# A change to a kernel

A Trainium2 kernel in raw Bass. Each change is traced through the code before it is run; then its result is given, and at the end why.

## The inputs

From the reference program:

~~~python
kernel_name = 'mk_recurrent_d1_jaxref_r8_0afde5'
~~~

The reference program's inputs, by name, type and shape:

~~~text
L0_attn_x: float32 [32, 256, 128]
L0_attn_ln1_w: float32 [128]
L0_attn_ln1_b: float32 [128]
L0_attn_ln2_w: float32 [128]
L0_attn_ln2_b: float32 [128]
L0_attn_time_decay: float32 [128]
L0_attn_time_first: float32 [128]
L0_attn_tmk: float32 [128]
L0_attn_tmv: float32 [128]
L0_attn_tmr: float32 [128]
L0_attn_att_kw: float32 [128, 128]
L0_attn_att_vw: float32 [128, 128]
L0_attn_att_rw: float32 [128, 128]
L0_attn_att_ow: float32 [128, 128]
L0_attn_f_tmk: float32 [128]
L0_attn_f_tmr: float32 [128]
L0_attn_f_kw: float32 [512, 128]
L0_attn_f_rw: float32 [128, 128]
L0_attn_f_vw: float32 [128, 512]
L0_ffn_gate_w: float32 [8, 128]
L0_ffn_shared_gate: float32 [256, 128]
L0_ffn_shared_up: float32 [256, 128]
L0_ffn_shared_down: float32 [128, 256]
L0_ffn_r_gate: float32 [8, 256, 128]
L0_ffn_r_up: float32 [8, 256, 128]
L0_ffn_r_down: float32 [8, 128, 256]
~~~

## The kernel

This version passes the check below. Parts that the changes do not touch are left out, as marked.

~~~python
import concourse.bass as bass
from concourse import mybir
from contextlib import ExitStack
BATCH, SEQ, CH = 32, 256, 128
TOKENS = BATCH * SEQ
P = 128
CHUNK = 512
BPC = CHUNK // SEQ
TPC = CHUNK // P
CHUNKS = TOKENS // CHUNK
TILES = TOKENS // P
FFN = 512
FQ = FFN // P
EXPERTS = 8
EF = 256
EQ = EF // P
GROUP = 4
GT = GROUP * TPC
XTILES = TILES + EXPERTS - 1
XROW = CH + 4
EXW = 2 * EF + EQ * CH
NOWHERE = 1 << 20
EPS = 1e-5
NEG = -1e38
NXS, NEW, NXH, NHX, AHEAD = 12, 5, 8, 3, 4
(V_G1, V_B1, V_G2, V_B2, V_DECAY, V_FIRST, V_TMK, V_TMV, V_TMR, V_FTMK, V_FTMR, V_W) = range(12)
# ... lines 27 to 59 stand in the diff
    f32, i32 = mybir.dt.float32, mybir.dt.int32
    ALU, ACT, AX = mybir.AluOpType, mybir.ActivationFunctionType, mybir.AxisListType
    xs_dram = nc.dram_tensor("tokens_by_expert", [XTILES * P, XROW], f32, kind="Internal").ap()
    routed_dram = nc.dram_tensor("routed_out", [TOKENS, CH], f32, kind="Internal").ap()
    ctx = ExitStack()
    with ctx:
        def sb(name, width, dt=f32):
            return ctx.enter_context(nc.sbuf_tensor(name, [P, width], dt))
        def sem(name):
            return ctx.enter_context(nc.semaphore(name))
        def bank(name):
            return ctx.enter_context(nc.psum_tensor(name, [P, CHUNK], f32))
        XN = sb("xn", TILES * XROW)
        XT = sb("xt", TOKENS)
        VEC = sb("vectors", 12)
        CST = sb("consts", NCST)
        ATT = sb("att", 5 * CH)
        FKW = sb("fkw", FFN)
        FVW = sb("fvw", FQ * CH)
        GW = sb("gw", EXPERTS)
        SUP = sb("sup", 2 * EF)
        SDN = sb("sdn", EQ * CH)
        PAD = sb("pad_row", XROW)
        R2 = sb("r2", TILES)
        POS = sb("pos", TILES, i32)
        ET = sb("expert_of_tile", 80, i32)
        NH = sb("minus_half", TILES)
# ... lines 87 to 94 stand in the diff
        XK, XV, XR = sb("xk", CHUNK), sb("xv", CHUNK), sb("xr", CHUNK)
# ... lines 96 to 102 left out
        X2, Z2 = sb("x2", CHUNK), sb("z2", CHUNK)
        BS2, MV2, SM2 = sb("x2_bs", TPC * 6), sb("x2_mv", TPC * 2), sb("x2_sm", 3 * TPC)
        H2 = sb("h2", BPC * (SEQ + 1))
        D2, XK2, XR2 = sb("d2", CHUNK), sb("xk2", CHUNK), sb("xr2", CHUNK)
# ... lines 107 to 127 stand in the diff
        s_pad = sem("pad_row_made")
        s_init = sem("constants_made")
        s_tok = sem("token_numbers_written")
        s_half = sem("output_weights_halved")
# ... lines 132 to 144 stand in the diff
        s_tt, s_tr = sem("tanh_d"), sem("tanh_r")
# ... lines 146 to 154 left out
        s_kv, s_u, s_s = sem("kv"), sem("u"), sem("s")
        s_sg, s_tg, s_su, s_hs = sem("sh_gate"), sem("sh_silu"), sem("sh_up"), sem("sh_h")
        s_sd, s_sh = sem("sh_down"), sem("sh_out")
        s_xs = [sem(f"xs_loaded{u}") for u in range(NXS)]
        s_ew = [sem(f"expert_weights_loaded{u}") for u in range(NEW)]
        s_xsc, s_bx, s_xh = sem("xs_scaled"), sem("x_transposed_and_down"), sem("xh_copied")
        s_gu, s_px, s_hx, s_dn = sem("gate_up"), sem("x_gated"), sem("x_h"), sem("x_down")
        s_yo = [sem(f"y_scattered{u}") for u in range(NXH)]
# ... lines 163 to 168 stand in the diff
            return VEC[:, n:n + 1]
        def tiles(ap):
            return ap.rearrange("p (j c) -> p j c", j=TPC)
# ... lines 172 to 179 left out
        def part(t, c, w):
            return t[:, c * w:(c + 1) * w]
        rows_of_xn = XN[:, :].rearrange("p (n c) -> p n c", c=XROW)
        def xn(c):
# ... lines 184 to 189 stand in the diff
        def rows(dram, c):
            return dram[c * CHUNK:(c + 1) * CHUNK, :].rearrange("(j p) c -> p j c", p=P)
        RT_CHOSEN = 4 * (CHUNKS // GROUP)
        RT_COUNTED = RT_CHOSEN + EXPERTS + 1
        RT_PLACED = RT_COUNTED + 12
# ... lines 195 to 202 stand in the diff
            else:
                eng.wait_ge(s_dn, t - 3)
        block = ctx.enter_context(nc.Block())
        def settle(eng):
            eng.sem_inc(s_settled, 1)
        @block.sync
        def _(sp):
            def load_x(c):
# ... lines 211 to 224 stand in the diff
                    sp.wait_ge(s_yo[m % NXH], 16 * (sent(m) + 1))
                sp.dma_start(XS[n % NXS][:, :], xs_dram[n * P:(n + 1) * P, :]).then_inc(s_xs[n % NXS], 16)
            def load_weights(n):
                if n >= NEW:
                    sp.wait_ge(s_dn, n - NEW + 1)
# ... lines 230 to 235 stand in the diff
                sp.wait_ge(s_sct[c], 16 * TPC)
            for n in range(NEW + AHEAD):
                load_rows(n)
            for n in range(NEW, XTILES):
# ... lines 240 to 298 stand in the diff
                if c > 0:
                    pe.wait_ge(s_d, c)
                for j in range(TPC):
                    last = nc.tensor.transpose(part(BK, j, P), part(Z1, j, P), ident)
                last.then_inc(s_z1t, 1)
            def key_value(c):
                pe.wait_ge(s_mix, 3 * c + 1)
                nc.tensor.matmul(BK[:, :], part(ATT, 0, CH), XK[:, :], start=True, stop=True).then_inc(s_k, 1)
# ... lines 307 to 314 stand in the diff
                if c > 1:
# ... lines 316 to 330 stand in the diff
            def z2_transpose(c):
# ... lines 332 to 350 left out
            def ffn_value(c):
                if c > 0:
                    pe.wait_ge(s_u, c)
                for q in range(FQ):
                    pe.wait_ge((s_kk, s_kd)[q % 2], 2 * c + 1 + q // 2)
                    for j in range(TPC):
                        last = nc.tensor.matmul(part(BO, j, CH), KK[:, q * CHUNK + j * P:q * CHUNK + (j + 1) * P],
                                                part(FVW, q, CH), start=(q + j == 0), stop=(q + j == FQ + TPC - 2))
# ... lines 359 to 395 stand in the diff
                    if n >= 2:
                        pe.wait_ge(s_hx, n - 1)
# ... lines 398 to 409 left out
                if n >= 2:
                    pe.wait_ge(s_hx, n - 1)
                    w, h = EW[(n - 2) % NEW], HX[(n - 2) % NHX]
                    for q in range(EQ):
# ... lines 414 to 427 stand in the diff
                    attention_out(i - 1)
                if P1:
                    z1_transpose(i + 1)
# ... lines 431 to 438 stand in the diff
                    z2_transpose(i - 1)
# ... lines 440 to 453 left out
                    receptance(i + 1)
# ... lines 455 to 472 stand in the diff
            for dst, src, s in ((VEC[:, 0:NVEC], vecs, s_w), (CST[:, :], cst, s_w), (GW[:, :], gate_w, s_w),
                                (ATT[:, :], att_w, s_wa), (SUP[:, :], sh_up, s_wa), (SDN[:, :], sh_dn, s_wa),
                                (FKW[:, :], f_kw, s_wa), (FVW[:, :], f_vw, s_wa)):
                act.dma_start(dst, src).then_inc(s, 16)
            def first_xn(c):
                act.wait_ge(s_nb, c + 1)
# ... lines 479 to 498 stand in the diff
                    act.wait_ge(s_mix, 3 * c)
                nc.scalar.activation(now(H1), batches(BK[:, :]), ACT.Identity, bias=vec(V_B1), scale=vec(V_G1))\
                  .then_inc(s_h1, 1)
# ... lines 502 to 542 left out
            def ffn_relu(c, q):
# ... lines 544 to 546 left out
                nc.scalar.activation(part(RK, q % 2, CHUNK), (FA, FB)[q % 2][:, :], ACT.Relu).then_inc(s_rk, 1)
            def ffn_square(c, q):
# ... lines 549 to 566 stand in the diff
                xs = XS[n % NXS]
                nc.scalar.activation(xs[:, 0:CH], xs[:, 0:CH], ACT.Identity, scale=xs[:, CH + 1:CH + 2])\
                  .then_inc(s_xsc, 1)
            def expert_slot(n):
# ... lines 571 to 581 left out
                if 0 <= n < XTILES:
                    act.wait_ge(s_gu, n + 1)
                    nc.scalar.activation(PX[n % 2][:, :], GU[n % 2][:, 0:EF], ACT.Silu).then_inc(s_px, 1)
                if 3 <= n + 4 < XTILES:
                    scale_rows(n + 4)
# ... lines 587 to 596 stand in the diff
                    elif kind == "E":
# ... lines 598 to 600 left out
            def step(i):
# ... lines 602 to 630 left out
                if C:
                    ffn_relu(i - 1, 2)
                    ffn_relu(i - 1, 3)
# ... lines 634 to 660 stand in the diff
        def _(pool):
            nc.gpsimd.memset(PAD[:, :], 0.0).then_inc(s_pad, 1)
            pool.wait_ge(s_pad, 1)
            nc.gpsimd.memset(PAD[:, CH:CH + 1].bitcast(i32), NOWHERE).then_inc(s_pad, 1)
# ... lines 665 to 670 left out
            pool.wait_ge(s_init, 4)
            def token_numbers():
                pool.wait_ge(s_w, 16 * 3)
                nc.gpsimd.tensor_copy(rows_of_xn[:, :, CH].bitcast(i32), CST[:, K_TOK:K_TOK + TILES]).then_inc(s_tok, 1)
# ... lines 675 to 696 stand in the diff
                    pool.wait_ge(s_mix, 3 * c)
# ... lines 698 to 723 left out
            def expert_slot(n):
                if n >= 2:
                    pool.wait_ge(s_xh, n + 3)
                    settle(pool)
                    nc.gpsimd.indirect_dma_start(
# ... lines 729 to 738 stand in the diff
                    scatter_rows(t)
            def step(i):
                C, T, P1 = 0 < i <= CHUNKS, i < CHUNKS, i + 1 < CHUNKS
                if C:
                    rstd_of_x2(i - 1)
                if P1:
# ... lines 745 to 769 stand in the diff
        def _(dve):
            def first_stats(c):
                dve.wait_ge(s_xi[c % 4], 16 * (c // 4 + 1))
                if c > 1:
# ... lines 774 to 784 stand in the diff
                ins.then_inc(s_rt, 1)
                dve.wait_ge(s_rt, done[0])
            E, J = EXPERTS, TILES
# ... lines 788 to 790 left out
            tot, before_me, counts, tiles_of, upto, base = rt[0], rt[1], rt[2], rt[3], rt[4], rt[5]
# ... lines 792 to 801 stand in the diff
                                             ALU.mult))
                link(nc.vector.tensor_reduce(POSF[:, a:b], cand, AX.X, ALU.max))
                nc.vector.tensor_tensor(oh_je, cand, POSF[:, a:b].unsqueeze(2).to_broadcast([P, GT, E]), ALU.is_equal)\
                  .then_inc(s_oh, 1)
            def routing_counts():
                dve.wait_ge(s_oh, CHUNKS // GROUP)
                for e in range(E):
                    link(nc.vector.tensor_tensor_scan(cum[:, e, :], CST[:, K_ONE:K_ONE + J], oh[:, e, :], 0.0,
                                                      ALU.mult, ALU.add))
# ... lines 811 to 818 stand in the diff
                link(nc.vector.tensor_tensor_scan(upto, CST[:, K_ONE:K_ONE + E], tiles_of, 0.0, ALU.mult, ALU.add))
                link(nc.vector.tensor_tensor(base, upto, tiles_of, ALU.subtract))
                link(nc.vector.tensor_scalar(base, base, float(P), -1.0, ALU.mult, ALU.add))
                link(nc.vector.tensor_tensor(base, base, before_me, ALU.add))
            def routing_rows():
                link(nc.vector.tensor_tensor(cum, cum, base.unsqueeze(2).to_broadcast([P, E, J]), ALU.add))
                link(nc.vector.tensor_tensor(cum, cum, oh, ALU.mult))
                link(nc.vector.tensor_reduce(POSF[:, :], CUM[:, :].rearrange("p (e j) -> p j e", e=E), AX.X, ALU.add))
                link(nc.vector.tensor_copy(POS[:, :], POSF[:, :]))
                X = 72
                last = CAND[0:1, 0:X * (E - 1)].rearrange("p (n e) -> p n e", e=E - 1)
                link(nc.vector.tensor_tensor(last, CST[0:1, K_TILE:K_TILE + X].unsqueeze(2).to_broadcast([1, X, E - 1]),
                                             upto[0:1, 0:E - 1].unsqueeze(1).to_broadcast([1, X, E - 1]), ALU.is_ge))
# ... lines 832 to 839 stand in the diff
                nc.vector.tensor_tensor(tiles(Z1[:, :]), xn(c), per_tile(part(R2, c, TPC)), ALU.mult)\
                  .then_inc(s_z1, 1)
# ... lines 842 to 916 left out
            def ffn_square(c, q):
# ... lines 918 to 921 left out
                nc.vector.tensor_tensor(part(KK, q, CHUNK), rk, rk, ALU.mult).then_inc(s_kd, 1)
            def make_s(c):
                dve.wait_ge(s_kv, c + 1)
# ... lines 925 to 939 stand in the diff
                    dve.wait_ge(s_px, n + 1)
                    if n >= NHX:
                        dve.wait_ge(s_dn, n - NHX + 1)
                    nc.vector.tensor_tensor(HX[n % NHX][:, :], PX[n % 2][:, :], GU[n % 2][:, EF:2 * EF], ALU.mult)\
                      .then_inc(s_hx, 1)
            def final_part(c):
# ... lines 946 to 965 stand in the diff
                    elif kind == "Z":
                        final_part(n)
            def step(i):
                C, T, P1 = 0 < i <= CHUNKS, i < CHUNKS, i + 1 < CHUNKS
# ... lines 970 to 992 stand in the diff
# ... lines 993 to 1005 left out
                if P1:
# ... lines 1007 to 1033 stand in the diff
    import numpy as np
# ... lines 1035 to 1075 left out
~~~

## The check

Each version is built for the chip and then run in the instruction-level simulator with its race detector on. The run must end, and the outputs must be finite and agree with the reference within bounds. A version can fail by a data race, a semaphore race, a deadlock, NaN or inf, wrong values, a read of memory that it has not written, or a refusal by the build. The simulator fills memory that was never written with NaN and refuses most reads of bytes that still belong to an earlier tile.

## Change 1, to the kernel above

~~~diff
--- before.py
+++ after.py
@@ -27,33 +27,40 @@
 NVEC = 11
 K_ID, K_TRI, K_ONE, K_E8, K_CAP, K_TILE, K_TOK = 0, 128, 256, 384, 392, 456, 536
 NCST = K_TOK + TILES
-EARLY, LATE = 14, 16
-E_STEP = 6
+FIRST = 4
+E_STEP, E_PLACE = 7, 4
+HELD = 3
+ADDED = 12
 def plan():
     steps = [[[] for _ in range(8)] for _ in range(CHUNKS + 2)]
-    shared = [("S", m, q) for m in range(EARLY) for q in range(2)] + [("D", EARLY - 1, 0)]
-    for k in range(8):
-        steps[0][k].append(shared.pop(0))
-    for i in range(1, E_STEP):
-        for k in (0, 2, 4, 6):
-            steps[i][k].append(shared.pop(0))
-    steps[E_STEP][0] += shared
+    def put(place, *item):
+        steps[place // 8][place % 8].append(item)
+    for c in range(FIRST, CHUNKS):
+        place = 2 * (c - FIRST)
+        for kind, lag in (("A", 0), ("B", 2), ("C", 3), ("G", 4)):
+            put(place + lag, kind, c)
+    for part, place in enumerate((4, 12, 20, 28, 29, 30, 31)):
+        put(place, "R", part)
+    shared = [("S", m, q) for m in range(CHUNKS) for q in range(2)] + [("D", CHUNKS - 1)]
+    del shared[:2]
+    for i in range(E_STEP):
+        for k in ((1, 4, 7) if i < 3 else (0, 2, 3, 5, 6)):
+            put(8 * i + k, *shared.pop(0))
+    for k, item in enumerate(shared):
+        put(8 * E_STEP + k, *item)
     slots = [("E", n) for n in range(-2, XTILES + 2)]
-    steps[E_STEP][0] += slots[:2]
+    first, places = 8 * E_STEP + E_PLACE, 8 * (CHUNKS - 1 - E_STEP) - E_PLACE
+    for slot in slots[:2]:
+        put(first, *slot)
     slots = slots[2:]
-    width = 9
     for n, slot in enumerate(slots):
-        place = n * 8 * width // len(slots)
-        steps[E_STEP + place // 8][place % 8].append(slot)
-    late = [("S", m, q) for m in range(EARLY, LATE) for q in range(2)] + [("D", LATE - 1, 0)]
-    for k, item in zip((0, 1, 2, 3, 4), late):
-        steps[CHUNKS][k].append(item)
-    for c in range(6):
-        steps[CHUNKS - 1][c + 2].append(("Z", c))
-    for c in range(6, CHUNKS - 3):
-        steps[CHUNKS][c - 6].append(("Z", c))
-    for c in range(CHUNKS - 3, CHUNKS + 1):
-        steps[CHUNKS + 1][0].append(("Z", c))
+        put(first + n * places // len(slots), *slot)
+    for c in range(7):
+        put(8 * (CHUNKS - 1) + 1 + c, "Z", c)
+    for c in range(7, 15):
+        put(8 * CHUNKS + c - 7, "Z", c)
+    put(8 * CHUNKS + 8, "Z", 15)
+    put(8 * CHUNKS + 9, "Z", 16)
     return steps
 PLAN = plan()
 def program(nc, x, vecs, cst, att_w, f_kw, f_vw, gate_w, sh_up, sh_dn, ex_w, out):
@@ -87,8 +94,9 @@
         XI = [sb(f"xi{u}", CHUNK) for u in range(4)]
         BS = [sb(f"bs{u}", TPC * 6) for u in range(2)]
         MV = sb("mv", TILES * 2)
-        NM, VE, RS, NB, V2 = (sb(n, TILES) for n in ("nm", "ve", "rs", "nb", "v2"))
-        MX, POSF = sb("mx", TILES), sb("posf", TILES)
+        VE, RS = sb("ve", 2 * TILES), sb("rs", 2 * TILES)
+        NM, NB, SD = (sb(n, TILES) for n in ("nm", "nb", "sd"))
+        MX, POSF, SC = sb("mx", TILES), sb("posf", TILES), sb("sc", TILES)
         RT = sb("rt", 8 * EXPERTS)
         Z1, D1 = sb("z1", CHUNK), sb("d1", CHUNK)
         H1 = sb("h1", BPC * (SEQ + 1))
@@ -107,21 +115,23 @@
         TF, UU = sb("tf", CHUNK), D2
         RK = sb("rk", 2 * CHUNK)
         KK = sb("kk", FQ * CHUNK)
-        CAND, OH, CUM = (KK[:, k * TILES * EXPERTS:(k + 1) * TILES * EXPERTS] for k in range(3))
         TG = [sb(f"tg{q}", CHUNK) for q in range(EQ)]
         HS = [sb(f"hs{u}", EQ * CHUNK) for u in range(2)]
         XS = [sb(f"xs{u}", XROW) for u in range(NXS)]
         EW = [sb(f"ew{u}", EXW) for u in range(NEW)]
-        XH = [sb(f"xh{u}", P + CH) for u in range(NXH)]
+        XHS = sb("xh", NXH * (P + CH))
+        XH = [XHS[:, u * (P + CH):(u + 1) * (P + CH)] for u in range(NXH)]
+        LG, CAND, OH, CUM = (XHS[:, k * TILES * EXPERTS:(k + 1) * TILES * EXPERTS] for k in range(4))
         PX = [sb(f"px{u}", EF) for u in range(2)]
         HX = [sb(f"hx{u}", EF) for u in range(NHX)]
+        SH = [EW[c][:, 0:CHUNK] for c in range(HELD)]
         RR = [EW[u][:, 0:CHUNK] for u in range(4)]
         BK, BV = bank("bank_k"), bank("bank_v")
         FA, FB = bank("bank_fa"), bank("bank_fb")
-        FBA = (FB, FA)
         BO = bank("bank_out")
         RING = [bank(f"bank_ring{u}") for u in range(3)]
         GU, BX = RING[0:2], RING[2]
+        SG, SU, BF = RING
         s_w = sem("vectors_constants_router_loaded")
         s_wa = sem("attention_and_shared_weights_loaded")
         s_fill = sem("xs_dram_filled")
@@ -132,13 +142,14 @@
         s_settled = sem("settled")
         s_xi = [sem(f"x_loaded{u}") for u in range(4)]
         s_bn, s_mv, s_nm, s_ve = sem("x_partial_stats"), sem("x_stats"), sem("x_minus_mean"), sem("x_var_eps")
-        s_rs, s_nb = sem("x_rstd"), sem("x_minus_mean_rstd")
+        s_rs, s_nb, s_ve2, s_std = sem("x_rstd"), sem("x_minus_mean_rstd"), sem("xn_var_eps"), sem("x_std")
         s_xn, s_xnt, s_xt = sem("xn_made"), sem("xn_transposed"), sem("xt_made")
-        s_v2, s_r2 = sem("xn_variance"), sem("r2")
+        s_r2, s_lgc = sem("r2"), sem("logits_kept")
         s_w0, s_w1 = sem("decay_exp"), sem("decay_negated")
         s_lg, s_rt, s_oh, s_rm = sem("logits"), sem("routing_chain"), sem("routing_side_chain"), sem("routing_prefix")
         s_sc = sem("scores_made")
         s_sct = [sem(f"rows_of_chunk{c}_scattered") for c in range(CHUNKS)]
+        s_held = sem("held_results_moved")
         s_z1, s_z1t, s_h1, s_d1, s_mix = sem("z1"), sem("z1_transposed"), sem("h1"), sem("d1"), sem("mixed")
         s_k, s_v, s_r = sem("k"), sem("v"), sem("r")
         s_pp, s_a, s_b, s_d, s_e1, s_e2 = sem("running_max"), sem("a"), sem("b"), sem("d"), sem("e1"), sem("e2")
@@ -163,6 +174,7 @@
         s_fx = [sem(f"final_x_loaded{u}") for u in range(4)]
         s_fr_in = [sem(f"final_routed_loaded{u}") for u in range(4)]
         s_fy, s_fw, s_fv, s_fo = sem("final_y"), sem("final_silu"), sem("final_gated"), sem("final_out")
+        s_pre, s_last = sem("x_copied_to_out"), sem("last_chunks_stored")
         s_out = [sem(f"out_stored{u}") for u in range(4)]
         ident = CST[:, K_ID:K_ID + P]
         def vec(n):
@@ -184,6 +196,8 @@
             return rows_of_xn[:, c * TPC:(c + 1) * TPC, 0:CH]
         def xn_tile(t):
             return XN[:, t * XROW:t * XROW + CH]
+        def halves(t, c):
+            return t[:, 2 * c * TPC:(2 * c + 1) * TPC], t[:, (2 * c + 1) * TPC:2 * (c + 1) * TPC]
         def stats(t, a, b):
             v = t[:, 2 * a:2 * b].rearrange("p (j s) -> p s j", s=2)
             return v[:, 0, :], v[:, 1, :]
@@ -195,8 +209,6 @@
         RT_DONE = RT_PLACED + 2
         def sent(n):
             return sum(1 for m in range(2, n) if m % NXH == n % NXH)
-        def ring(k):
-            return RING[k % 3]
         def transposed(eng, t):
             if t < 4:
                 eng.wait_ge(s_bx, t + 1)
@@ -211,14 +223,12 @@
                 if c >= 4:
                     sp.wait_ge(s_xn, c - 3)
                 sp.dma_start(tiles(XI[c % 4][:, :]), rows(x, c)).then_inc(s_xi[c % 4], 16)
-            for c in range(4):
+            for c in range(CHUNKS):
                 load_x(c)
-            for c in range(4, CHUNKS):
-                load_x(c)
-                if c == CHUNKS - 1:
-                    sp.wait_ge(s_pad, 2)
-                    sp.dma_start(xs_dram.rearrange("(n p) c -> p n c", p=P),
-                                 PAD[:, :].unsqueeze(1).to_broadcast([P, XTILES, XROW])).then_inc(s_fill, 16)
+            sp.wait_ge(s_pad, 2)
+            sp.dma_start(xs_dram.rearrange("(n p) c -> p n c", p=P),
+                         PAD[:, :].unsqueeze(1).to_broadcast([P, XTILES, XROW])).then_inc(s_fill, 16)
+            sp.dma_start(out[0:ADDED * CHUNK, :], x[0:ADDED * CHUNK, :]).then_inc(s_pre, 16)
             def load_rows(n):
                 if n >= NXS:
                     m = n - NXS + 2
@@ -230,6 +240,7 @@
                 e = nc.sync.value_load(ET[0:1, n:n + 1], min_val=0, max_val=EXPERTS - 1)
                 sp.dma_start(EW[n % NEW][:, :], ex_w[bass.ds(e * P, P), :]).then_inc(s_ew[n % NEW], 16)
             sp.wait_ge(s_rt, RT_DONE)
+            sp.wait_ge(s_held, HELD)
             for n in range(NEW):
                 load_weights(n)
             for c in range(CHUNKS):
@@ -240,59 +251,45 @@
                 load_weights(n)
                 if n + AHEAD < XTILES:
                     load_rows(n + AHEAD)
-            def load_final_x(c):
-                if c >= 4:
-                    sp.wait_ge(s_fo, c - 3)
-                else:
-                    sp.wait_ge(s_xn, CHUNKS)
-                sp.dma_start(tiles(XI[c % 4][:, :]), rows(x, c)).then_inc(s_fx[c % 4], 16)
             def load_final_routed(c):
                 if c >= 4:
                     sp.wait_ge(s_fy, c - 3)
                 sp.dma_start(tiles(RR[c % 4]), rows(routed_dram, c)).then_inc(s_fr_in[c % 4], 16)
             def store(c):
-                sp.wait_ge(s_fo, c + 1)
-                sp.dma_start(rows(out, c), xn(c)).then_inc(s_out[c % 4], 16)
-            for c in range(4):
-                load_final_x(c)
+                sp.wait_ge(s_fo, c - ADDED + 1)
+                sp.dma_start(rows(out, c), xn(c)).then_inc(s_last, 16)
+            sp.wait_ge(s_xn, CHUNKS)
+            for c in range(ADDED, CHUNKS):
+                sp.dma_start(tiles(XI[c % 4][:, :]), rows(x, c)).then_inc(s_fx[c % 4], 16)
             for u in range(NXH):
                 sp.wait_ge(s_yo[u], 16 * sum(1 for m in range(2, XTILES + 2) if m % NXH == u))
-            for c in range(4):
+            for c in range(CHUNKS):
                 load_final_routed(c)
-            for c in range(CHUNKS):
-                if c + 4 < CHUNKS:
-                    load_final_routed(c + 4)
-                if c > 0:
-                    store(c - 1)
-                    if c + 3 < CHUNKS:
-                        load_final_x(c + 3)
-            store(CHUNKS - 1)
+            for c in range(ADDED, CHUNKS):
+                store(c)
             for u in range(4):
-                sp.wait_ge(s_out[u], 16 * (CHUNKS // 4))
+                sp.wait_ge(s_out[u], 16 * (ADDED // 4))
+            sp.wait_ge(s_last, 16 * (CHUNKS - ADDED))
         @block.tensor
         def _(pe):
             def first_transpose(c):
                 pe.wait_ge(s_xn, c + 1)
-                if c >= 2:
-                    pe.wait_ge(s_xt, c - 1)
-                b = (BO, BV)[c % 2]
-                for j in range(TPC):
-                    last = nc.tensor.transpose(part(b, j, P), xn_tile(c * TPC + j), ident)
+                if c > 0:
+                    pe.wait_ge(s_lgc, c)
+                for j in range(TPC):
+                    last = nc.tensor.transpose(part(BF, j, P), xn_tile(c * TPC + j), ident)
                 last.then_inc(s_xnt, 1)
             def logits(c):
                 pe.wait_ge(s_xt, c + 1)
-                g = c // GROUP
-                if c % GROUP == 0 and g > 1:
-                    pe.wait_ge(s_rt, 4 * (g - 2) + 2)
-                for j in range(TPC):
-                    t = c * TPC + j
-                    last = nc.tensor.matmul(part(FBA[g % 2], t % GT, EXPERTS), part(XT, t, P), GW[:, :],
+                for j in range(TPC):
+                    last = nc.tensor.matmul(part(BF, j, EXPERTS), part(XT, c * TPC + j, P), GW[:, :],
                                             start=True, stop=True)
                 last.then_inc(s_lg, 1)
             def routing_prefix():
                 pe.wait_ge(s_rt, RT_COUNTED)
-                nc.tensor.matmul(FB[:, 0:EXPERTS], CST[:, K_TRI:K_TRI + P], RT[:, 0:EXPERTS], start=True, stop=True)
-                nc.tensor.matmul(FB[:, EXPERTS:2 * EXPERTS], CST[:, K_ONE:K_ONE + P], RT[:, 0:EXPERTS],
+                pe.wait_ge(s_lgc, CHUNKS)
+                nc.tensor.matmul(BF[:, 0:EXPERTS], CST[:, K_TRI:K_TRI + P], RT[:, 0:EXPERTS], start=True, stop=True)
+                nc.tensor.matmul(BF[:, EXPERTS:2 * EXPERTS], CST[:, K_ONE:K_ONE + P], RT[:, 0:EXPERTS],
                                  start=True, stop=True).then_inc(s_rm, 1)
             def z1_transpose(c):
                 pe.wait_ge(s_z1, c + 1)
@@ -307,8 +304,6 @@
                 pe.wait_ge(s_mix, 3 * c + 2)
                 if c > 0:
                     pe.wait_ge(s_n2, c)
-                else:
-                    pe.wait_ge(s_xt, CHUNKS)
                 nc.tensor.matmul(BV[:, :], part(ATT, 1, CH), XV[:, :], start=True, stop=True).then_inc(s_v, 1)
             def receptance(c):
                 pe.wait_ge(s_mix, 3 * c + 3)
@@ -316,15 +311,11 @@
                     pe.wait_ge(s_rk, 4 * c - 5)
                 elif c > 0:
                     pe.wait_ge(s_tr, c)
-                else:
-                    pe.wait_ge(s_rt, RT_CHOSEN - 2)
                 nc.tensor.matmul(FA[:, :], part(ATT, 2, CH), XR[:, :], start=True, stop=True).then_inc(s_r, 1)
             def attention_out(c):
                 pe.wait_ge(s_rw, c + 1)
                 if c > 0:
                     pe.wait_ge(s_rk, 4 * c)
-                else:
-                    pe.wait_ge(s_rt, RT_DONE)
                 for j in range(TPC):
                     last = nc.tensor.matmul(part(FB, j, CH), part(RW, j, P), part(ATT, 3, CH), start=True, stop=True)
                 last.then_inc(s_att, 1)
@@ -359,37 +350,33 @@
                 last.then_inc(s_kv, 1)
             def shared_down(m):
                 pe.wait_ge(s_hs, 2 * m + 2)
-                b, h = ring(5 * (m + 1) + 2), HS[m % 2]
+                pe.wait_ge(s_tg, min(2 * m + 3, 2 * CHUNKS))
+                h = HS[m % 2]
                 for j in range(TPC):
                     for q in range(EQ):
-                        last = nc.tensor.matmul(part(b, j, CH), h[:, q * CHUNK + j * P:q * CHUNK + (j + 1) * P],
+                        last = nc.tensor.matmul(part(SG, j, CH), h[:, q * CHUNK + j * P:q * CHUNK + (j + 1) * P],
                                                 part(SDN, q, CH), start=(q == 0), stop=(q == EQ - 1))
                 last.then_inc(s_sd, 1)
             def shared_part(m, q):
                 if q == 0:
-                    if m == EARLY:
-                        pe.wait_ge(s_hx, XTILES)
-                        pe.wait_ge(s_xh, XTILES + 4)
-                    if m > 1:
-                        pe.wait_ge(s_sh, m - 1)
-                    elif m == 0:
-                        pe.wait_ge(s_xt, 1)
-                else:
-                    pe.wait_ge(s_tg, 2 * m + 1)
-                nc.tensor.matmul(ring(5 * m + 3 * q)[:, :], part(SUP, q, P), part(XT, m, CHUNK), start=True, stop=True)\
+                    pe.wait_ge(s_xt, m + 1)
+                if m + q > 0:
+                    pe.wait_ge(s_tg, 2 * m + q)
+                if m > 0 and q == 1:
+                    pe.wait_ge(s_sh, m)
+                nc.tensor.matmul(SG[:, :], part(SUP, q, P), part(XT, m, CHUNK), start=True, stop=True)\
                   .then_inc(s_sg, 1)
-                if q == 1:
-                    pe.wait_ge(s_hs, 2 * m + 1)
-                elif m > 0:
-                    pe.wait_ge(s_tg, 2 * m)
-                nc.tensor.matmul(ring(5 * m + 3 * q + 1)[:, :], part(SUP, EQ + q, P), part(XT, m, CHUNK),
+                if m + q > 0:
+                    pe.wait_ge(s_hs, 2 * m + q)
+                nc.tensor.matmul(SU[:, :], part(SUP, EQ + q, P), part(XT, m, CHUNK),
                                  start=True, stop=True).then_inc(s_su, 1)
-                if q == 0 and m not in (0, EARLY):
+                if q == 0 and m > 0:
                     shared_down(m - 1)
             def expert_slot(n):
                 if n == -2:
-                    pe.wait_ge(s_hs, 2 * EARLY)
-                    pe.wait_ge(s_sh, EARLY)
+                    pe.wait_ge(s_hs, 2 * CHUNKS)
+                    pe.wait_ge(s_sh, CHUNKS)
+                    pe.wait_ge(s_rt, RT_PLACED)
                 if 0 <= n < XTILES:
                     pe.wait_ge(s_xh, n + 1)
                     pe.wait_ge(s_ew[n % NEW], 16 * (n // NEW + 1))
@@ -414,14 +401,33 @@
                         last = nc.tensor.matmul(BX[:, P:P + CH], part(h, q, P), part(w, 2 * EQ + q, CH),
                                                 start=(q == 0), stop=(q == EQ - 1))
                     last.then_inc(s_dn, 1)
+            def final_sum(c):
+                if c < CHUNKS:
+                    b = RING[c % 3]
+                    pe.wait_ge(s_fr_in[c % 4], 16 * (c // 4 + 1))
+                    if c >= 3:
+                        pe.wait_ge(s_fw, c - 2)
+                    elif c == 0:
+                        pe.wait_ge(s_hx, XTILES)
+                        pe.wait_ge(s_xh, XTILES + 4)
+                    nc.tensor.matmul(b[:, :], ident, RR[c % 4], start=True, stop=False)
+                    nc.tensor.matmul(b[:, :], ident, part(XT, c, CHUNK), start=False, stop=True).then_inc(s_fy, 1)
             def fill(i, k):
                 for kind, n, q in [(item + (0,))[:3] for item in PLAN[i][k]]:
-                    if kind == "S":
+                    if kind == "B":
+                        first_transpose(n)
+                    elif kind == "C":
+                        logits(n)
+                    elif kind == "R" and n == 5:
+                        routing_prefix()
+                    elif kind == "S":
                         shared_part(n, q)
                     elif kind == "D":
                         shared_down(n)
                     elif kind == "E":
                         expert_slot(n)
+                    elif kind == "Z":
+                        final_sum(n)
             def step(i):
                 C, P1 = 0 < i <= CHUNKS, i + 1 < CHUNKS
                 if C:
@@ -431,8 +437,6 @@
                 fill(i, 0)
                 fill(i, 1)
                 fill(i, 2)
-                if i == 0:
-                    routing_prefix()
                 fill(i, 3)
                 fill(i, 4)
                 if C:
@@ -455,18 +459,22 @@
                 if C:
                     ffn_value(i - 1)
             pe.wait_ge(s_w, 16 * 3)
-            for c in range(CHUNKS):
-                first_transpose(c)
-                if c > 0:
-                    logits(c - 1)
-                if c == 9:
-                    z1_transpose(0)
-            logits(CHUNKS - 1)
+            first_transpose(0)
+            z1_transpose(0)
+            logits(0)
             pe.wait_ge(s_wa, 16 * 5)
             pe.wait_ge(s_half, 1)
+            shared_part(0, 0)
+            first_transpose(1)
+            logits(1)
+            shared_part(0, 1)
+            first_transpose(2)
             key_value(0)
+            logits(2)
             receptance(0)
-            for i in range(CHUNKS + 1):
+            first_transpose(3)
+            logits(3)
+            for i in range(CHUNKS + 2):
                 step(i)
         @block.scalar
         def _(act):
@@ -479,20 +487,23 @@
                 for j in range(TPC):
                     t = c * TPC + j
                     last = nc.scalar.activation(xn_tile(t), part(XI[c % 4], j, P), ACT.Identity,
-                                                bias=NB[:, t:t + 1], scale=RS[:, t:t + 1])
+                                                bias=NB[:, t:t + 1], scale=part(RS, 2 * c * TPC + j, 1))
                 last.then_inc(s_xn, 1)
             def first_xt(c):
                 act.wait_ge(s_xnt, c + 1)
-                nc.scalar.activation(part(XT, c, CHUNK), (BO, BV)[c % 2][:, :], ACT.Copy).then_inc(s_xt, 1)
-            def second_rstd(a, b, n):
-                act.wait_ge(s_v2, 3 * n + 3)
-                nc.scalar.activation(R2[:, a:b], V2[:, a:b], ACT.Ln).then_inc(s_r2, 1)
-                act.wait_ge(s_r2, 2 * n + 1)
-                nc.scalar.activation(R2[:, a:b], R2[:, a:b], ACT.Exp, scale=-0.5).then_inc(s_r2, 1)
+                nc.scalar.activation(part(XT, c, CHUNK), BF[:, :], ACT.Copy).then_inc(s_xt, 1)
             def scores():
                 act.wait_ge(s_rt, RT_CHOSEN - 3)
                 act.wait_ge(s_tok, 1)
-                nc.scalar.activation(rows_of_xn[:, :, CH + 1], MX[:, :], ACT.Sigmoid).then_inc(s_sc, 1)
+                nc.scalar.activation(SC[:, :], MX[:, :], ACT.Exp, scale=-1.0).then_inc(s_sc, 1)
+                act.wait_ge(s_sc, 1)
+                nc.scalar.activation(SC[:, :], SC[:, :], ACT.Ln, bias=CST[:, K_ONE:K_ONE + 1]).then_inc(s_sc, 1)
+                act.wait_ge(s_sc, 2)
+                nc.scalar.activation(rows_of_xn[:, :, CH + 1], SC[:, :], ACT.Exp, scale=-1.0).then_inc(s_sc, 1)
+            def move_held(c):
+                act.wait_ge(s_s, c + 1)
+                act.wait_ge(s_sct[c], 16 * TPC)
+                nc.scalar.activation(xn(c), tiles(SH[c]), ACT.Copy).then_inc(s_held, 1)
             def make_h1(c):
                 act.wait_ge(s_z1t, c + 1)
                 if c > 0:
@@ -549,18 +560,16 @@
                 act.wait_ge(s_rk, 4 * c + q + 1)
                 if q == 0 and c > 0:
                     act.wait_ge(s_kv, c)
-                elif q == 0:
-                    act.wait_ge(s_rt, RT_DONE)
                 nc.scalar.activation(part(KK, q, CHUNK), part(RK, q % 2, CHUNK), ACT.Square).then_inc(s_kk, 1)
             def shared_out(m):
                 act.wait_ge(s_sd, m + 1)
-                nc.scalar.activation(part(XT, m, CHUNK), ring(5 * (m + 1) + 2)[:, :], ACT.Copy).then_inc(s_sh, 1)
+                nc.scalar.activation(part(XT, m, CHUNK), SG[:, :], ACT.Copy).then_inc(s_sh, 1)
             def shared_part(m, q):
                 act.wait_ge(s_sg, 2 * m + q + 1)
                 if m > 0:
                     act.wait_ge(s_hs, 2 * m + q - 1)
-                nc.scalar.activation(TG[q][:, :], ring(5 * m + 3 * q)[:, :], ACT.Silu).then_inc(s_tg, 1)
-                if q == 0 and m not in (0, EARLY):
+                nc.scalar.activation(TG[q][:, :], SG[:, :], ACT.Silu).then_inc(s_tg, 1)
+                if q == 0 and m > 0:
                     shared_out(m - 1)
             def scale_rows(n):
                 act.wait_ge(s_xs[n % NXS], 16 * (n // NXS + 1))
@@ -587,10 +596,14 @@
             def final_part(c):
                 if c < CHUNKS:
                     act.wait_ge(s_fy, c + 1)
-                    nc.scalar.activation(part(XT, c, CHUNK), part(XT, c, CHUNK), ACT.Silu).then_inc(s_fw, 1)
+                    nc.scalar.activation(part(XT, c, CHUNK), RING[c % 3][:, :], ACT.Silu).then_inc(s_fw, 1)
             def fill(i, k):
                 for kind, n, q in [(item + (0,))[:3] for item in PLAN[i][k]]:
-                    if kind == "S":
+                    if kind == "B":
+                        first_xn(n)
+                    elif kind == "C":
+                        first_xt(n)
+                    elif kind == "S":
                         shared_part(n, q)
                     elif kind == "D":
                         shared_out(n)
@@ -634,27 +647,34 @@
                     ffn_square(i - 1, 2)
                 if P1:
                     decays(i + 1)
+                if i == 3:
+                    scores()
                 if T:
                     nc.scalar.preload_act_table_set("silu_and_others")
+                if i == 5:
+                    for c in range(HELD):
+                        move_held(c)
             nc.scalar.preload_act_table_set("natural_log_exp_and_others")
             act.wait_ge(s_w, 16 * 3)
             nc.scalar.activation(vec(V_W), vec(V_DECAY), ACT.Exp).then_inc(s_w0, 1)
-            for c in range(CHUNKS):
-                first_xn(c)
-                if c > 0:
-                    first_xt(c - 1)
-                if c == 5:
-                    second_rstd(0, GT, 0)
-                    act.wait_ge(s_wa, 16 * 5)
-                    nc.scalar.activation(part(ATT, 3, CH), part(ATT, 3, CH), ACT.Copy, scale=0.5).then_inc(s_half, 1)
-                if c == 10:
-                    act.wait_ge(s_init, 3)
-                    make_h1(0)
-            first_xt(CHUNKS - 1)
-            second_rstd(GT, TILES, 1)
+            nc.scalar.preload_act_table_set("silu_and_others")
+            first_xn(0)
+            first_xt(0)
+            act.wait_ge(s_init, 3)
+            make_h1(0)
+            first_xn(1)
+            act.wait_ge(s_wa, 16 * 5)
+            nc.scalar.activation(part(ATT, 3, CH), part(ATT, 3, CH), ACT.Copy, scale=0.5).then_inc(s_half, 1)
+            first_xt(1)
+            shared_part(0, 0)
+            first_xn(2)
+            first_xt(2)
+            shared_part(0, 1)
+            first_xn(3)
+            nc.scalar.preload_act_table_set("natural_log_exp_and_others")
             decays(0)
-            scores()
             nc.scalar.preload_act_table_set("silu_and_others")
+            first_xt(3)
             for i in range(CHUNKS + 2):
                 step(i)
         @block.gpsimd
@@ -675,22 +695,23 @@
             def first(c):
                 a, b = c * TPC, (c + 1) * TPC
                 mean, var = stats(MV, a, b)
+                ve, ve2 = halves(VE, c)
+                rs, rs2 = halves(RS, c)
                 pool.wait_ge(s_mv, TPC * (c + 1))
                 settle(pool)
-                nc.gpsimd.tensor_scalar(VE[:, a:b], var, EPS, None, ALU.add).then_inc(s_ve, 1)
+                nc.gpsimd.tensor_scalar(ve, var, EPS, None, ALU.add).then_inc(s_ve, 1)
+                nc.gpsimd.tensor_scalar(ve2, var, 1.0 + EPS, EPS * EPS, ALU.mult, ALU.add).then_inc(s_ve2, 1)
                 nc.gpsimd.tensor_scalar(NM[:, a:b], mean, -1.0, None, ALU.mult).then_inc(s_nm, 1)
                 pool.wait_ge(s_ve, c + 1)
-                nc.gpsimd.tensor_tensor(RS[:, a:b], VE[:, a:b], NH[:, 0:TPC], ALU.pow).then_inc(s_rs, 1)
+                pool.wait_ge(s_ve2, c + 1)
+                nc.gpsimd.tensor_tensor(part(RS, c, 2 * TPC), part(VE, c, 2 * TPC), NH[:, 0:2 * TPC], ALU.pow)\
+                  .then_inc(s_rs, 1)
                 pool.wait_ge(s_nm, c + 1)
                 pool.wait_ge(s_rs, c + 1)
-                nc.gpsimd.tensor_tensor(NB[:, a:b], NM[:, a:b], RS[:, a:b], ALU.mult).then_inc(s_nb, 1)
-            def second_variance(a, b, n):
-                mean, var = stats(MV, a, b)
-                nc.gpsimd.tensor_tensor(V2[:, a:b], RS[:, a:b], var, ALU.mult).then_inc(s_v2, 1)
-                pool.wait_ge(s_v2, 3 * n + 1)
-                nc.gpsimd.tensor_tensor(V2[:, a:b], V2[:, a:b], RS[:, a:b], ALU.mult).then_inc(s_v2, 1)
-                pool.wait_ge(s_v2, 3 * n + 2)
-                nc.gpsimd.tensor_scalar(V2[:, a:b], V2[:, a:b], EPS, None, ALU.add).then_inc(s_v2, 1)
+                nc.gpsimd.tensor_tensor(NB[:, a:b], NM[:, a:b], rs, ALU.mult).then_inc(s_nb, 1)
+                nc.gpsimd.tensor_tensor(SD[:, a:b], ve, rs, ALU.mult).then_inc(s_std, 1)
+                pool.wait_ge(s_std, c + 1)
+                nc.gpsimd.tensor_tensor(R2[:, a:b], SD[:, a:b], rs2, ALU.mult).then_inc(s_r2, 1)
             def make_d1(c):
                 pool.wait_ge(s_h1, c + 1)
                 if c > 0:
@@ -729,10 +750,21 @@
                         routed_dram, bass.IndirectOffsetOnAxis(ap=XS[(n - 2) % NXS][:, CH:CH + 1].bitcast(i32), axis=0),
                         XH[n % NXH][:, P:P + CH], None,
                         bounds_check=TOKENS - 1, oob_is_err=False).then_inc(s_yo[n % NXH], 16)
+            def final_store(c):
+                if 0 < c <= ADDED:
+                    if c == 1:
+                        pool.wait_ge(s_pre, 16)
+                    pool.wait_ge(s_fv, c)
+                    settle(pool)
+                    nc.gpsimd.dma_start(rows(out, c - 1), xn(c - 1), accum_op=ALU.add).then_inc(s_out[(c - 1) % 4], 16)
             def fill(i, k):
                 for kind, n, q in [(item + (0,))[:3] for item in PLAN[i][k]]:
-                    if kind == "E":
+                    if kind == "A":
+                        first(n)
+                    elif kind == "E":
                         expert_slot(n)
+                    elif kind == "Z":
+                        final_store(n)
             sending = iter(range(TILES))
             def scatter(count):
                 for _, t in zip(range(count), sending):
@@ -745,25 +777,23 @@
                     make_d1(i + 1)
                 for k in range(4):
                     fill(i, k)
-                if 0 < i < E_STEP:
-                    scatter(12)
+                if i == 4:
+                    pool.wait_ge(s_fill, 16)
+                    pool.wait_ge(s_rt, RT_PLACED)
+                    pool.wait_ge(s_sc, 3)
+                    pool.wait_ge(s_tok, 1)
+                if 4 <= i <= E_STEP:
+                    scatter(18)
                 for k in range(4, 8):
                     fill(i, k)
-                if i == 0:
-                    pool.wait_ge(s_fill, 16)
-                    pool.wait_ge(s_rt, RT_PLACED)
-                    pool.wait_ge(s_sc, 1)
-                    pool.wait_ge(s_tok, 1)
-                    scatter(4)
                 if T:
                     make_rw(i)
+            first(0)
             token_numbers()
-            for c in range(CHUNKS):
-                first(c)
-                if c == 3:
-                    second_variance(0, GT, 0)
-            second_variance(GT, TILES, 1)
+            first(1)
+            first(2)
             make_d1(0)
+            first(3)
             for i in range(CHUNKS + 2):
                 step(i)
         @block.vector
@@ -774,11 +804,13 @@
                     dve.wait_ge(s_mv, TPC * (c - 1))
                 for j in range(TPC):
                     nc.vector.bn_stats(part(BS[c % 2], j, 6), part(XI[c % 4], j, P)).then_inc(s_bn, 1)
-            def first_aggregate(c):
                 dve.wait_ge(s_bn, TPC * c + TPC)
                 settle(dve)
                 for j in range(TPC):
                     nc.vector.bn_aggr(part(MV, c * TPC + j, 2), part(BS[c % 2], j, 6)).then_inc(s_mv, 1)
+            def keep_logits(c):
+                dve.wait_ge(s_lg, c + 1)
+                nc.vector.tensor_copy(part(LG, c, TPC * EXPERTS), BF[:, 0:TPC * EXPERTS]).then_inc(s_lgc, 1)
             done = [0]
             def link(ins):
                 done[0] += 1
@@ -792,10 +824,10 @@
             cmp = CAND[:, :].rearrange("p (e k) -> p e k", e=E)
             def routing_choice(g):
                 a, b = g * GT, (g + 1) * GT
-                lg = part(FBA[g % 2], 0, GT * E).rearrange("p (j e) -> p j e", e=E)
+                lg = part(LG, g, GT * E).rearrange("p (j e) -> p j e", e=E)
                 cand = part(CAND, g, GT * E).rearrange("p (j e) -> p j e", e=E)
                 oh_je = OH[:, :].rearrange("p (e j) -> p j e", e=E)[:, a:b, :]
-                dve.wait_ge(s_lg, GROUP * (g + 1))
+                dve.wait_ge(s_lgc, GROUP * (g + 1))
                 link(nc.vector.tensor_reduce(MX[:, a:b], lg, AX.X, ALU.max))
                 link(nc.vector.tensor_tensor(cand, lg, MX[:, a:b].unsqueeze(2).to_broadcast([P, GT, E]), ALU.is_equal))
                 link(nc.vector.tensor_tensor(cand, cand, CST[:, K_E8:K_E8 + E].unsqueeze(1).to_broadcast([P, GT, E]),
@@ -811,8 +843,8 @@
                 link(nc.vector.tensor_copy(tot, cum[:, :, J - 1]))
             def routing_starts():
                 dve.wait_ge(s_rm, 1)
-                link(nc.vector.tensor_copy(before_me, FB[:, 0:E]))
-                link(nc.vector.tensor_copy(counts, FB[:, E:2 * E]))
+                link(nc.vector.tensor_copy(before_me, BF[:, 0:E]))
+                link(nc.vector.tensor_copy(counts, BF[:, E:2 * E]))
                 link(nc.vector.tensor_tensor(cmp, counts.unsqueeze(2).to_broadcast([P, E, J]),
                                              CST[:, K_CAP:K_CAP + J].unsqueeze(1).to_broadcast([P, E, J]), ALU.is_gt))
                 link(nc.vector.tensor_reduce(tiles_of, cmp, AX.X, ALU.add))
@@ -832,8 +864,17 @@
                 nc.vector.tensor_reduce(CUM[0:1, 0:X], last, AX.X, ALU.add).then_inc(s_oh, 1)
                 dve.wait_ge(s_oh, CHUNKS // GROUP + 1)
                 link(nc.vector.tensor_copy(ET[0:1, 0:X], CUM[0:1, 0:X]))
+            def routing(n):
+                if n < CHUNKS // GROUP:
+                    routing_choice(n)
+                elif n == 4:
+                    routing_counts()
+                elif n == 5:
+                    routing_starts()
+                else:
+                    routing_rows()
             def make_z1(c):
-                dve.wait_ge(s_r2, 2 if c < GROUP else 4)
+                dve.wait_ge(s_r2, c + 1)
                 dve.wait_ge(s_xn, c + 1)
                 if c > 0:
                     dve.wait_ge(s_z1t, c)
@@ -925,15 +966,17 @@
                 dve.wait_ge(s_tf, c + 1)
                 nc.vector.scalar_tensor_tensor(UU[:, :], TF[:, :], 1.0, BO[:, :], ALU.add, ALU.mult).then_inc(s_u, 1)
                 dve.wait_ge(s_u, c + 1)
-                dve.wait_ge(s_sct[c], 16 * TPC)
-                nc.vector.scalar_tensor_tensor(xn(c), tiles(UU[:, :]), 0.5, tiles(X2[:, :]), ALU.mult, ALU.add)\
+                if c >= HELD:
+                    dve.wait_ge(s_sct[c], 16 * TPC)
+                dst = xn(c) if c >= HELD else tiles(SH[c])
+                nc.vector.scalar_tensor_tensor(dst, tiles(UU[:, :]), 0.5, tiles(X2[:, :]), ALU.mult, ALU.add)\
                   .then_inc(s_s, 1)
             def shared_part(m, q):
                 dve.wait_ge(s_tg, 2 * m + q + 1)
                 dve.wait_ge(s_su, 2 * m + q + 1)
                 if q == 0 and m > 1:
                     dve.wait_ge(s_sd, m - 1)
-                nc.vector.tensor_tensor(part(HS[m % 2], q, CHUNK), TG[q][:, :], ring(5 * m + 3 * q + 1)[:, :], ALU.mult)\
+                nc.vector.tensor_tensor(part(HS[m % 2], q, CHUNK), TG[q][:, :], SU[:, :], ALU.mult)\
                   .then_inc(s_hs, 1)
             def expert_slot(n):
                 if 0 <= n < XTILES:
@@ -946,20 +989,24 @@
                 if c > 0:
                     dve.wait_ge(s_fw, c)
                     dve.wait_ge(s_s, c)
+                    if c == 1:
+                        dve.wait_ge(s_held, HELD)
                     nc.vector.tensor_tensor(xn(c - 1), tiles(part(XT, c - 1, CHUNK)), xn(c - 1), ALU.mult)\
                       .then_inc(s_fv, 1)
-                if c < CHUNKS:
-                    dve.wait_ge(s_fr_in[c % 4], 16 * (c // 4 + 1))
-                    dve.wait_ge(s_sh, c + 1)
-                    nc.vector.tensor_tensor(part(XT, c, CHUNK), RR[c % 4], part(XT, c, CHUNK), ALU.add).then_inc(s_fy, 1)
-                if c > 0:
+                if c > ADDED:
                     u = (c - 1) % 4
                     dve.wait_ge(s_fv, c)
-                    dve.wait_ge(s_fx[u], 16 * ((c - 1) // 4 + 1))
+                    dve.wait_ge(s_fx[u], 16)
                     nc.vector.tensor_tensor(xn(c - 1), xn(c - 1), tiles(XI[u][:, :]), ALU.add).then_inc(s_fo, 1)
             def fill(i, k):
                 for kind, n, q in [(item + (0,))[:3] for item in PLAN[i][k]]:
-                    if kind == "S":
+                    if kind == "A":
+                        first_stats(n)
+                    elif kind == "G":
+                        keep_logits(n)
+                    elif kind == "R":
+                        routing(n)
+                    elif kind == "S":
                         shared_part(n, q)
                     elif kind == "E":
                         expert_slot(n)
@@ -970,23 +1017,17 @@
                 if C:
                     make_x2(i - 1)
                 fill(i, 0)
-                if i == 0:
-                    routing_counts()
                 if T:
                     wkv_b(i)
                 fill(i, 1)
                 if T:
                     wkv_a(i)
                 fill(i, 2)
-                if i == 0:
-                    routing_starts()
                 if T:
                     den_and_num(i)
                 fill(i, 3)
                 if P1:
                     time_mixes(i + 1)
-                if i == 0:
-                    routing_rows()
                 fill(i, 4)
                 if C:
                     channel_mixes(i - 1)
@@ -1007,27 +1048,26 @@
                     differences(i + 1)
                 if C:
                     make_s(i - 1)
-            for c in range(CHUNKS):
-                first_stats(c)
-                if c > 0:
-                    first_aggregate(c - 1)
-                if c == 1:
-                    dve.wait_ge(s_w, 16 * 3)
-                    dve.wait_ge(s_w0, 1)
-                    nc.vector.tensor_scalar(vec(V_W), vec(V_W), -1.0, None, ALU.mult).then_inc(s_w1, 1)
-                    dve.wait_ge(s_w1, 1)
-                    dve.wait_ge(s_init, 3)
-                if c in (7, 11):
-                    routing_choice((c - 7) // GROUP)
-                if c == 9:
-                    make_z1(0)
-            first_aggregate(CHUNKS - 1)
+            first_stats(0)
+            dve.wait_ge(s_w, 16 * 3)
+            dve.wait_ge(s_w0, 1)
+            nc.vector.tensor_scalar(vec(V_W), vec(V_W), -1.0, None, ALU.mult).then_inc(s_w1, 1)
+            dve.wait_ge(s_w1, 1)
+            dve.wait_ge(s_init, 3)
+            first_stats(1)
+            make_z1(0)
+            first_stats(2)
+            keep_logits(0)
+            first_stats(3)
             time_mixes(0)
-            routing_choice(2)
-            routing_choice(3)
+            shared_part(0, 0)
+            keep_logits(1)
+            make_z1(1)
             running_max(0)
             differences(0)
-            make_z1(1)
+            shared_part(0, 1)
+            keep_logits(2)
+            keep_logits(3)
             for i in range(CHUNKS + 2):
                 step(i)
 def constants():
~~~

### Trace

1. The hunks in order.
- plan(): new kinds A, B, C, G, R; `E_STEP, E_PLACE = 7, 4`, `HELD = 3`, `ADDED = 12`; Z moved.
- SBUF: VE and RS doubled, SD and SC added, V2 removed; LG, CAND, OH, CUM move from KK to XHS; SH aliases EW[0..2].
- PSUM: RING named SG, SU, BF; first transposes and logits leave BO/BV/FA/FB for BF.
- Semaphores: s_ve2, s_std, s_lgc, s_held, s_pre, s_last added; s_v2 removed.
- SP: x copied into `out` for 12 chunks, s_held wait, new final loads and stores.
- PE: BF transposes and logits, shared ring rewritten, `final_sum`, loop to CHUNKS + 2.
- ACT: SC sigmoid, `move_held`, Silu from RING. Pool: new `first`, accumulating `final_store`. DVE: `keep_logits`, `routing`, held `make_s`, new `final_part`.

2. The plan by hand. Chunk c has A at 2(c-4), B +2, C +3, G +4. c=4: 0, 2, 3, 4. c=10: 12, 14, 15, 16. c=15: 22, 24, 25, 26. R0..R3 at 4, 12, 20, 28 need kept chunks 0-3, 4-7, 8-11, 12-15; G of 7, 11, 15 are at 10, 18, 26. All precede. R4, R5, R6 sit at 29, 30, 31. After `del shared[:2]` 30 S and one D remain; steps 0-6 take 9 + 20 = 29, so S(15,1) and D(15) land on 56 and 57. E starts at 60 and its last is 60 + 72*60//73 = 119. Z0 is at 121, Z16 at 137, inside 18 steps.

3. Is BF reused safely? `first_transpose(c)` waits `s_lgc, c` (logits c-1 copied out); `logits(c)` waits `s_xt, c + 1` (transpose copied out); `keep_logits(c)` waits `s_lg, c + 1`. At place 4 PE issues T5 needing s_lgc 5, which is G(4) at DVE place 4, fed by logits(4) at place 3. `routing_prefix` waits `s_lgc, CHUNKS`. Slot -2 waits RT_PLACED, past the DVE copies of BF. Each access is separated by a completion semaphore, so the bank collision the Trainium skill describes for PSUM does not arise.

4. Could the prologue cycle? PE: T0, z1T0, lg0, S(0,0), T1, lg1, S(0,1), T2, kv0, lg2, r0, T3, lg3. T1 needs xn 2 and lgc 1; DVE keep(0) follows stats2 and z1(0), whose inputs are pool first(0) and ACT xn(0). S(0,1) needs tg 1 (ACT after xt1, which needs only T1) and hs 1 (DVE after time_mixes(0), fed by z1T0, h1(0), pool d1(0)). T2 needs keep(1), after DVE S(0,0). ACT's xt3 follows decays(0), fed by DVE differences(0), ahead of DVE S(0,1). T3 needs keep(2) and xn 4. Every edge goes backwards; no cycle is found.

5. Step cycles. Pool runs `make_d1(i+1)` before fill 0, and ACT's B at k=2 needs pool's A at k=0. PE's z1_transpose precedes fill 0. Where ACT's make_h1 stands in the step is left out; an order after fill 2 would be a cycle, but nothing printed says so. PE key_value's second matmul into BV belongs to the same function as BK, so v(0) exists before step 0 blocks on T5.

6. Shared ring. S(m,0): `s_tg, 2m` frees SG from (m-1,1). SU waits `s_hs, 2m`. `shared_down(m-1)` waits `s_tg` 2m+1, so gate (m,0) has been read before the down product overwrites SG. S(m,1) waits `s_sh, m`. For m=15 the D waits min(33, 32) = 32. TG: s_hs 2m+q-1 is the product of (m-1,q). XT: shared_out(4) comes at S(5,0), place 23 at k=7 of step 2, after logits(4) at place 3. Orderly throughout.

7. XHS aliasing: 8*256 = 2048 = 4*512, exact. After RT_PLACED, DVE still uses CAND and CUM for ET. Can an XH copy land earlier? XH comes from transposed XS, loaded by SP only after `s_rt, RT_DONE` and all s_sct. The chain closes it. The dropped RT_DONE waits on KK, FA and FB guarded aliases that no longer exist.

8. Link counts. Choice 4 each gives 16; counts 9 gives 25 = RT_COUNTED; starts 8 plus rows 4 gives 37 = RT_PLACED; two more RT_DONE. `scores` waits 13, the MX of group 3. Its Exp, Ln, Exp each wait s_sc; 1/(1+exp(-x)) results, and pool waits `s_sc, 3`. SC is written before each read.

9. Statistics. halves(c) are columns 8c..8c+3 and 8c+4..8c+7; part(VE, c, 8) matches, and ACT's scale uses 2cTPC+j. rs2 = (var(1+EPS)+EPS²)^-1/2, times sqrt(var+EPS), equals rsqrt(var/(var+EPS)+EPS). s_r2 is now one per chunk and `make_z1` waits c+1. Pool reads ve, rs, SD after their semaphores.

10. Held chunks. make_s(0..2) write EW[0..2]; SP's weights wait `s_held, HELD`. Scatters 18 per step from 4: 18, 36, 54, 64. make_s(3) at the end of step 4 needs tiles 12-15, sent mid step 4. move_held at the end of step 5 waits s_s and s_sct[0..2], both met in step 4. SP is behind on weights until then, but slot -2 is in step 7. DVE's later read waits `s_held` at c == 1.

11. Final stage. final_sum(0) waits s_hx 71 and s_xh 75, one per slot; c≥3 waits `s_fw, c - 2`, Silu of chunk c-3, same bank. The pair is start=True then False into one bank with no other group in it. RR[c%4] reload waits s_fy c-3, raised by the matmul that read it; matmuls complete in order. ACT overwrites XT after s_fy. XI reloads wait `s_xn, CHUNKS`; s_fx 16 once per slot.

12. Stores. Chunks 0-11 go through pool's accumulating DMA: the skill gives per-element accumulate to SWDGE only, which gpsimd is, and warns that it must not overlap another writer. The x copy is closed by `pool.wait_ge(s_pre, 16)`, and chunks name disjoint rows. s_out gets 3 per slot, 16*(12//4). Chunks 12-15 get four s_last increments, waited as 64 in total, so no partial count is trusted. c-ADDED+1 runs 1..4, matching s_fo.

13. PE's added step 17 has C and P1 false; Z15 and Z16 lie there. Unprinted lines of that step are not guessed at. Space: VE, RS, SD, SC less V2 add 768 bytes; the total cannot be formed from printed lines. Eight PSUM banks remain.

14. Weighing: no fault is established. The remaining doubt is a cycle through the unprinted ACT step order (step 5). The riskiest new access is `move_held` into xn(c), closed by `act.wait_ge(s_sct[c], 16 * TPC)`; next is the accumulate into `out`, closed by s_pre. The forecast is a pass, with deadlock as the likeliest alternative.

Verdict before the run: it passes the check (chance of passing: 80 in 100).

### Result

The version passed the check.

## Why change 1 passed

A near version failed with a semaphore race:

~~~text
SemaphoreRace: SP (I-1475) increments semaphore 248:out_stored0 from 48 to 64 and is not ordered after Pool (I-8561)'s wait for it >= 48, which can be met by Pool (I-6693) (incremented it to 16), Pool (I-6705) (incremented it to 32), Pool (I-6731) (incremented it to 48) and also by Pool (I-6705) (incremented it to 32), Pool (I-6731) (incremented it to 48) and this update: on hardware the wait may pass after either.
~~~

From that version to this one:

~~~diff
--- before.py
+++ after.py
@@ -175,5 +175,5 @@
         s_fr_in = [sem(f"final_routed_loaded{u}") for u in range(4)]
         s_fy, s_fw, s_fv, s_fo = sem("final_y"), sem("final_silu"), sem("final_gated"), sem("final_out")
-        s_pre = sem("x_copied_to_out")
+        s_pre, s_last = sem("x_copied_to_out"), sem("last_chunks_stored")
         s_out = [sem(f"out_stored{u}") for u in range(4)]
         ident = CST[:, K_ID:K_ID + P]
@@ -258,5 +258,5 @@
             def store(c):
                 sp.wait_ge(s_fo, c - ADDED + 1)
-                sp.dma_start(rows(out, c), xn(c)).then_inc(s_out[c % 4], 16)
+                sp.dma_start(rows(out, c), xn(c)).then_inc(s_last, 16)
             sp.wait_ge(s_xn, CHUNKS)
             for c in range(ADDED, CHUNKS):
@@ -269,5 +269,6 @@
                 store(c)
             for u in range(4):
-                sp.wait_ge(s_out[u], 16 * (CHUNKS // 4))
+                sp.wait_ge(s_out[u], 16 * (ADDED // 4))
+            sp.wait_ge(s_last, 16 * (CHUNKS - ADDED))
         @block.tensor
         def _(pe):
~~~

The place that could most easily have broken is the counting of finished stores. Chunks 0 to 11 leave through the Pool queue, `accum_op=ALU.add).then_inc(s_out[(c - 1) % 4], 16)`; chunks 12 to 15 leave through SP. The line that keeps them apart is `sp.dma_start(rows(out, c), xn(c)).then_inc(s_last, 16)`.

In the near version that line ended in `then_inc(s_out[c % 4], 16)`. So `out_stored0` had three Pool increments (16, 32, 48) and one from SP, I-1475. The message says Pool I-8561's wait for >= 48 can be met by all three Pool increments, or by two of them plus SP's. No printed `pool.wait_ge` names `s_out`; the message does not say where that wait comes from.

The rule is the message's: a wait must not be met by different sets of increments. The DMA page gives the same hazard: two DMAs in flight that share a semaphore can fill each other's count.

Now `s_out` is raised by Pool alone, three times per slot. SP waits for 48 on each, the whole total, and for `16 * (CHUNKS - ADDED)`, which is 64, on `s_last`.

The accumulate's other writer, the copy of x into `out`, is closed by `pool.wait_ge(s_pre, 16)`. Nothing here was run on a chip.

The trace in hindsight. The forecast was right. Step 12 decided it: it counted both semaphores and saw whole totals, but not that two issuing queues on one `s_out` was the danger.

Step 1: "LG, CAND, OH, CUM move from KK to XHS" is false for LG, which is new; before the change the logits were read from FA and FB.

Step 7: "The dropped RT_DONE waits on KK, FA and FB" is false for FA, whose dropped wait in `receptance` was `RT_CHOSEN - 2`.

Step 8: "Its Exp, Ln, Exp each wait s_sc" is false for the first Exp, which waits `s_rt` and `s_tok`.

Step 10: "both met in step 4" is false for `s_s`: `make_s(2)` raises it to 3 in step 3.

Step 11: "s_hx 71 and s_xh 75, one per slot" is false for `s_hx`: 75 slots run, and only the 71 with `0 <= n < XTILES` raise it. The `s_xh` count rests on left-out lines. "raised by the matmul that read it" is false too: the first matmul of the pair reads `RR[c % 4]`, and the second, which reads XT, raises `s_fy`; the step's in-order completion still covers the reload.

The pass settles, in the build and the simulator, step 5's cycle doubt, which rested on ACT's left-out order, and step 13's unformed space total.

To carry over. When a change moves some of a stream of DMAs to another issuing queue, list who increments each completion semaphore, and check that no wait can be met by a different mix of those increments.
